# A change to a kernel

A Trainium2 kernel in Tile for eight cores. Each change is traced through the code before it is run; then its result is given, and at the end why.

## The inputs

From the reference program:

~~~python
kernel_name = 'mk_adj_resnorm_d1_adj_128_269211'
_drawn_inputs = setup_float32
def setup_float32(seed: int = 0):
    np.random.seed(seed)
    _w = jnp.asarray
    def _rec_inputs():
        import jax
        import jax.numpy as jnp
        _gk = jax.random.key(0)
        x = -9.806e-05 + 1 * jax.random.normal(jax.random.fold_in(_gk, 1), (8192, 128), jnp.float32)
        _a = jax.random.bernoulli(jax.random.fold_in(_gk, 2), 0.00390625, (8192, 8192))
        _a = jnp.logical_or(_a, jnp.eye(8192, dtype=bool))
        _af = _a.astype(jnp.float32)
        _af = _af * jax.random.uniform(jax.random.fold_in(_gk, 3), (8192, 8192), jnp.float32, 0.05, 1)
        adj = _af
        return x, adj
    x, adj = _rec_inputs()
    def _L0_gnn_setup():
        import jax, jax.numpy as jnp
        import numpy as np
        def _lap_mul(A, x):
            d = 1.0 / jnp.sqrt(jnp.sum(A, axis=-1))
            return d[:, None] * (A @ (d[:, None] * x))
        key = jax.random.key(0)
        k1, k2, k3, k4, k5, k6 = jax.random.split(key, 6)
        N, D_IN, D_OUT = (4096, 128, 128)
        x = jax.random.normal(k1, (N, D_IN), dtype=jnp.float32)
        A = jax.random.uniform(k2, (N, N), dtype=jnp.float32)
        s1 = 1.0 / np.sqrt(D_IN)
        W1 = jax.random.uniform(k3, (D_IN, D_OUT), minval=-s1, maxval=s1, dtype=jnp.float32)
        b1 = jax.random.uniform(k4, (D_OUT,), minval=-s1, maxval=s1, dtype=jnp.float32)
        W2 = jax.random.uniform(k5, (D_IN, D_OUT), minval=-s1, maxval=s1, dtype=jnp.float32)
        b2 = jax.random.uniform(k6, (D_OUT,), minval=-s1, maxval=s1, dtype=jnp.float32)
        return {'x': x, 'A': A, 'W1': W1, 'b1': b1, 'W2': W2, 'b2': b2, 'sigma': 1, 'k': 4}
    _L0_gnn_all = _L0_gnn_setup()
    _L0_gnn_in = {k: v for k, v in _L0_gnn_all.items() if k in ('W1', 'b1', 'W2', 'b2', )}
    del _L0_gnn_all
    return {
        "x": x,
        "adj": adj,
        "L0_gnn_W1": _L0_gnn_in["W1"],
        "L0_gnn_b1": _L0_gnn_in["b1"],
        "L0_gnn_W2": _L0_gnn_in["W2"],
        "L0_gnn_b2": _L0_gnn_in["b2"],
    }
def setup_float32(seed=0):
    import zlib
    import numpy as np
    out = dict(_drawn_inputs(seed))
    spreads = {}
    factors = {}
    for name, (base, spread) in spreads.items():
        noise = np.random.default_rng([zlib.crc32(name.encode()), seed]).standard_normal(out[name].shape)
        drawn = base * np.exp(spread * noise) if base else spread * noise
        out[name] = jnp.asarray(drawn.astype(out[name].dtype))
    for name, factor in factors.items():
        out[name] = (out[name] * factor).astype(out[name].dtype)
    return out
def setup_inputs():
    return {k: jnp.asarray(v).astype(jnp.bfloat16) for k, v in setup_float32(0).items()}
~~~

## The kernel

This version passes the check below.

~~~python
import concourse.bass as bass
import concourse.tile as tile
from concourse import mybir
from concourse.masks import make_identity
F32 = mybir.dt.float32
BF16 = mybir.dt.bfloat16
FP16 = mybir.dt.float16
I32 = mybir.dt.int32
U32 = mybir.dt.uint32
U16 = mybir.dt.uint16
ACTF = mybir.ActivationFunctionType
OP = mybir.AluOpType
AX = mybir.AxisListType
ET = mybir.EngineType
ALL8 = [list(range(8))]
NT = 8
PE_SUM = (1, 3, 5)
KB = 1024
A0, B0, C0, D0 = 0, 16 * KB, 32 * KB, 56 * KB
DSIZE = 14 * KB
def input_shard_spec():
    return {"adj": (("core_a", "core_b", "hbm"), None)}
def _allgather(tc, *groups, between=None):
    with tc.collective(replica_groups=ALL8, shared_outs=[o for g in groups for o, _ in g], sems=len(groups)) as cc:
        incs = []
        for recv, g in zip(cc.sems, groups):
            incs.append(sum(cc.remote_dma_broadcast_einops(o, i, remote_sem=recv, repeat="R p f -> S p R f") for o, i in g))
        if between is not None:
            between()
        for recv, g, inc in zip(cc.sems, groups, incs):
            cc.wait_inc(recv, inc, acquire=[o for o, _ in g])
def kernel(tc, ins, outs):
    nc = tc.nc
    adj, x = ins["adj"], ins["x"]
    out = outs[0]
    adj_v = adj.rearrange("(G c i q) (R g m) -> G c q g i R m", G=4, c=4, i=32, q=2, R=8, g=4, m=256)
    out_v = out.rearrange("(r g c i q) d -> c g i r (q d)", r=8, g=4, c=4, i=32, q=2)
    xt_v = x.rearrange("(r g c i q) d -> g c q i r d", r=8, g=4, c=4, i=32, q=2)
    with (
        tc.sbuf_pool(name="const", bufs=1) as cp,
        tc.sbuf_pool(name="ov", bufs=1) as ov,
        tc.psum_pool(name="ps", bufs=1) as pp,
        tc.tile_pool(name="dram", bufs=1, space=bass.MemoryType.DRAM) as dp,
    ):
        nc.scalar.preload_act_table_set("natural_log_exp_and_others")
        pid = nc.gpsimd.partition_id()
        AT = cp.tile([128, 32, 1024], U32, name="AT")
        ATb = AT[:].bitcast(BF16).rearrange("p b (i two) -> p b i two", two=2)
        xown = cp.tile([128, NT, 128], BF16, name="xown")
        xo = x[bass.ds(pid * 1024, 1024), :].rearrange("(g c i q) d -> g i c (q d)", g=4, c=4, i=32, q=2)
        ident = cp.tile([128, 128], BF16, name="ident")
        make_identity(nc, ident[:])
        ones_bf = cp.tile([128, 1], BF16, name="ones_bf")
        nc.vector.memset(ones_bf[:], 1.0)
        ones_f = cp.tile([128, 128], F32, name="ones_f")
        nc.vector.memset(ones_f[:], 1.0)
        neghalf = cp.tile([128, 128], F32, name="neghalf")
        nc.vector.memset(neghalf[:], -0.5)
        zero_bf = cp.tile([128, 512], BF16, name="zero_bf")
        nc.vector.memset(zero_bf[:], 0.0)
        ones_row = cp.tile([128, 128], BF16, name="ones_row")
        nc.vector.memset(ones_row[:], 1.0)
        lnb = cp.tile([128, 1], F32, name="lnb")
        nc.vector.memset(lnb[:], 1e-5)
        io128i = cp.tile([128, 128], I32, name="io128i")
        nc.gpsimd.iota(io128i[:], pattern=[[1, 128]], base=0, channel_multiplier=0)
        io128 = cp.tile([128, 128], BF16, name="io128")
        nc.gpsimd.tensor_copy(io128[:], io128i[:])
        pi = cp.tile([128, 1], I32, name="pi")
        nc.gpsimd.iota(pi[:], pattern=[[0, 1]], base=0, channel_multiplier=1)
        pm = cp.tile([128, 1], I32, name="pm")
        nc.vector.tensor_scalar(pm[:], pi[:], 31, None, op0=OP.bitwise_and)
        pf = cp.tile([128, 1], F32, name="pf")
        nc.vector.tensor_copy(pf[:], pm[:])
        na1 = cp.tile([128, 1], F32, name="na1")
        na2 = cp.tile([128, 1], F32, name="na2")
        nc.vector.tensor_scalar(na1[:], pf[:], 1.0, -1.0, op0=OP.is_ge, op1=OP.mult)
        nc.vector.tensor_scalar(na2[:], pf[:], 2.0, -1.0, op0=OP.is_ge, op1=OP.mult)
        qb = cp.tile([128, 4, 8], I32, name="qb")
        for q in range(4):
            nc.gpsimd.iota(qb[:, q, :], pattern=[[0, 8]], base=(q % 2) * 4096 + 512 * (q // 2), channel_multiplier=0)
        for g in range(4):
            nc.gpsimd.dma_start(out=xown[32 * g:32 * g + 32].rearrange("p (c q) d -> p c (q d)", q=2), in_=xo[g])
        W1 = cp.tile([128, 128], BF16, name="W1")
        W2 = cp.tile([128, 128], BF16, name="W2")
        b1c = cp.tile([128, 1], BF16, name="b1c")
        b1f = cp.tile([128, 1], F32, name="b1f")
        b2r = cp.tile([128, 128], BF16, name="b2r")
        nc.gpsimd.dma_start(out=W1[:], in_=ins["L0_gnn_W1"][:, :])
        nc.gpsimd.dma_start(out=W2[:], in_=ins["L0_gnn_W2"][:, :])
        nc.gpsimd.dma_start(out=b1c[:], in_=ins["L0_gnn_b1"].rearrange("(p o) -> p o", o=1))
        nc.gpsimd.dma_start(out=b2r[:], in_=ins["L0_gnn_b2"].rearrange("(o d) -> o d", o=1).to_broadcast([128, 128]))
        rsum = cp.tile([128, NT], F32, name="rsum")
        zT = cp.tile([128, 1024], BF16, name="zT")
        nbias = cp.tile([128, NT], F32, name="nbias")
        eps = cp.tile([128, NT], F32, name="eps")
        d2v = cp.tile([128, NT], F32, name="d2v")
        idx = cp.tile([128, NT, 4], U32, name="idx")
        Sall = cp.tile([128, NT, 4], F32, name="Sall")
        acc = [pp.tile([128, 512], F32, name=f"acc{h}") for h in range(2)]
        def wk(name):
            return pp.tile([128, 1024], F32, name=name, tag="wk", bufs=3)
        def zero_acc(a):
            for h in range(2):
                nc.tensor.matmul(a[h][:], ones_row[:], zero_bf[:], start=True, stop=False)
        def inv_sqrt(dst, src, bias=0.0):
            nc.scalar.activation(dst, src, ACTF.Ln, bias=bias)
            nc.scalar.activation(dst, dst, ACTF.Exp, scale=-0.5)
        def a_block(R, s, u, v):
            return ATb[:, R * 4 + s // 2, u:v, s % 2]
        zall = [ov.tile([128, 8, 512], BF16, name=f"zall{h}", offset=A0 + 8 * KB * h) for h in range(2)]
        y1 = [ov.tile([128, 8, 128], BF16, name=f"y1_{t}", offset=B0 + 2 * KB * t) for t in range(NT)]
        sel = ov.tile([128, 32], F32, name="sel", offset=D0 + 6 * KB)
        dbc = [ov.tile([128, 512], F32, name=f"dbc{h}", offset=D0 + 2 * KB * h) for h in range(2)]
        hT = ov.tile([128, 1024], BF16, name="hT", offset=D0 + 4 * KB)
        nc.vector.tensor_scalar(sel[:], io128[:, 0:32], pf[:], None, op0=OP.is_equal)
        def product1(piece, u, v, last=False):
            for r in range(8):
                nc.tensor.matmul(acc[u // 512][:, u % 512:(v - 1) % 512 + 1], y1[piece][:, r, :], a_block(r, piece, u, v), start=False, stop=last and r == 7)
        def prod_cols(piece, n):
            product1(piece, 0, min(n * 128, 512))
            if n > 4:
                product1(piece, 512, n * 128)
        with tc.manual_schedule(engines={ET.PE, ET.Activation, ET.DVE, ET.Pool}):
            zero_acc(acc)
            junk = ov.tile([128, 2048], BF16, name="junk", offset=A0 + 8 * KB)
            junk2 = ov.tile([128, 2048], BF16, name="junk2", offset=A0 + 12 * KB)
            dg = [ov.tile([128, 4, 128], F32, name=f"dg{h}", offset=D0 + 10 * KB + 2 * KB * h) for h in range(2)]
            def dbc_mm(h, a, b):
                dps = wk("dps")
                nc.tensor.matmul(dps[:, a * 128:b * 128], ones_f[:], dg[h][:, a:b, :].rearrange("p a b -> p (a b)"), start=True, stop=True)
                nc.vector.tensor_copy(dbc[h][:, a * 128:b * 128], dps[:, a * 128:b * 128])
            rps = [None] * NT
            def dchain(t):
                dt_ = ov.tile([128, 1], F32, name=f"d_{t}", offset=D0 + 8 * KB + 512 + 32 * t)
                inv_sqrt(dt_[:], rps[t][:, 0:1])
                ysrc = ov.tile([128, 128], BF16, name=f"ysrc{t}", offset=D0 + 9 * KB + 256 * (t % 2))
                nc.scalar.activation(ysrc[:], xown[:, t, :], ACTF.Copy, scale=dt_[:])
                def mk_dg():
                    nc.gpsimd.tensor_scalar(dg[t // 4][:, t % 4, :], ident[:], dt_[:], None, op0=OP.mult)
                    if t == NT - 1:
                        fill_key(2)
                nc.scalar.activation(rsum[:, t:t + 1], rps[t][:, 0:1], ACTF.Copy)
                if t == NT - 1:
                    fill_key(1)
                _allgather(tc, [(y1[t][:], ysrc[:])], between=mk_dg)
            keys = [None] * 3
            def fill_key(k):
                keys[k] = ov.tile([128, 2048], F32, name=f"key{k}", offset=C0 + 8 * KB * k)
                nc.gpsimd.iota(keys[k][:].bitcast(I32), pattern=[[1024, 4], [1, 512]], base=0, channel_multiplier=0)
            for t in range(NT):
                part = ov.tile([128, 4], F32, name=f"part{t}", offset=D0 + 8 * KB + 32 * t)
                for G in range(4):
                    n = t * 4 + G
                    stg = ov.tile([128, 2048], BF16, name=f"stg{n}", offset=C0 + 4 * KB * (n % 6))
                    for g in range(4):
                        nc.sync.dma_start(out=stg[32 * g:32 * g + 32, :].rearrange("p (r m) -> p r m", r=8),
                                          in_=adj_v[G, t // 2, t % 2, g])
                    i0 = t * 128 + G * 32
                    if G == 3:
                        nc.vector.tensor_scalar(junk2[:], stg[:], 1.0, 0.0, op0=OP.mult, op1=OP.add, accum_out=part[:, G:G + 1])
                    nc.vector.transpose(AT[:, :, i0:i0 + 32], stg[:].bitcast(U32).rearrange("p (c i) -> p c i", i=32))
                    if G < 2 or (G == 2 and t not in PE_SUM):
                        nc.scalar.activation(junk[:], stg[:], ACTF.Copy, accum_out=part[:, G:G + 1])
                    if G == 0 and t > 0:
                        dchain(t - 1)
                rps[t] = wk("rp")
                if t in PE_SUM:
                    for b in range(64):
                        nc.tensor.matmul(rps[t][64:96, 0:1], ATb[:, b // 2, t * 128 + 64:t * 128 + 96, b % 2], ones_bf[:],
                                         start=(b == 0), stop=(b == 63))
                for G in range(4):
                    if G != 2 or t not in PE_SUM:
                        nc.tensor.matmul(rps[t][32 * G:32 * G + 32, 0:1], sel[:], part[:, G:G + 1], start=True, stop=True)
                if t == NT - 1:
                    dchain(t)
                for pc in range(t - 1):
                    product1(pc, t * 128, (t + 1) * 128)
                if t == 6:
                    dbc_mm(0, 0, 4)
                if 0 < t < NT - 1:
                    prod_cols(t - 1, t + 1)
            def prod_half(piece, h, r0=0, r1=8):
                for r in range(r0, r1):
                    nc.tensor.matmul(acc[h][:], y1[piece][:, r, :], a_block(r, piece, h * 512, h * 512 + 512),
                                     start=False, stop=piece == NT - 1 and r == 7)
            prod_half(6, 0)
            dbc_mm(1, 0, 4)
            prod_half(7, 0)
            nc.vector.tensor_copy(b1f[:], b1c[:])
            augall = [ov.tile([128, 8, 512], BF16, name=f"augall{h}", offset=B0 + 8 * KB * h) for h in range(2)]
            zp, sp, zsq, zl = [None] * 2, [None] * 2, [None] * 2, [None] * 2
            def z_a(h):
                sl = slice(h * 512, (h + 1) * 512)
                nc.vector.tensor_mul(hT[:, sl], acc[h][:], dbc[h][:])
                zp[h] = wk("zp")
                nc.tensor.matmul(zp[h][:, :512], W1[:], hT[:, sl], start=True, stop=True)
                zl[h] = ov.tile([128, 512], F32, name=f"zl{h}", offset=D0 + 6 * KB + 2 * KB * h)
                nc.scalar.activation(zl[h][:], zp[h][:, :512], ACTF.Identity, bias=b1f[:])
                nc.vector.scalar_tensor_tensor(zT[:, sl], zl[h][:], 0.1, zl[h][:], op0=OP.mult, op1=OP.max)
                zsq[h] = ov.tile([128, 512], F32, name=f"zsq{h}", offset=D0 + 2 * KB * h)
                nc.scalar.activation(zsq[h][:], zT[:, sl], ACTF.Square)
            def z_b(h):
                sl = slice(h * 512, (h + 1) * 512)
                sp[h] = wk("sp")
                nc.tensor.matmul(sp[h][:, :512], neghalf[:], zsq[h][:], start=True, stop=True)
                hi = ov.tile([128, 512], BF16, name=f"hi{h}", offset=D0 + 10 * KB)
                nc.scalar.activation(hi[:], sp[h][:, :512], ACTF.Copy)
                u = ov.tile([128, 512], F32, name=f"u{h}", offset=D0 + 6 * KB + 2 * KB * h)
                nc.vector.scalar_tensor_tensor(u[:], hi[:], na1[:], sp[h][:, :512], op0=OP.mult, op1=OP.add)
                mid = ov.tile([128, 512], BF16, name=f"mid{h}", offset=D0 + 11 * KB)
                nc.vector.tensor_copy(mid[:], u[:])
                aug = ov.tile([128, 512], BF16, name=f"aug{h}", offset=D0 + 12 * KB + KB * h)
                nc.vector.scalar_tensor_tensor(aug[:], mid[:], na2[:], u[:], op0=OP.mult, op1=OP.add)
                _allgather(tc, [(zall[h][:], zT[:, sl])],
                           [(augall[h][32 * g:32 * g + 3], aug[32 * g:32 * g + 3, :]) for g in range(4)])
            def z_c(h):
                bp = wk("bp")
                for k in range(4):
                    nc.tensor.matmul(bp[:, k:k + 1], zsq[h][:, k * 128:(k + 1) * 128], ones_f[:, 0:1], start=True, stop=True)
                nc.vector.tensor_scalar(nbias[:, 4 * h:4 * h + 4], bp[:, 0:4], -(1.0 + 2.0 ** -19), -(2.0 ** -13), op0=OP.mult, op1=OP.add)
                nc.vector.tensor_scalar(eps[:, 4 * h:4 * h + 4], bp[:, 0:4], -(2.0 ** -19), -(2.0 ** -13) + 1e-10, op0=OP.mult, op1=OP.add)
            z_a(0)
            fill_key(0)
            prod_half(6, 1)
            z_b(0)
            prod_half(7, 1)
            z_c(0)
            z_a(1)
            z_b(1)
            z_c(1)
            xtab = dp.tile([8, 8, 128, 128], BF16, name="xtab")
            xtf = xtab[:].rearrange("r s p d -> (r s p) d")
            for c in range(4):
                for q in range(2):
                    for g in range(4):
                        nc.sync.dma_start(out=xtab[:, 2 * c + q, 32 * g:32 * g + 32, :].rearrange("r p d -> p r d"),
                                          in_=xt_v[g, c, q])
            acc2 = [pp.tile([128, 512], F32, name=f"acc{h}") for h in range(2)]
            zero_acc(acc2)
            y2 = [None] * NT
            xg = [[None] * 4 for _ in range(NT)]
            dead = AT[:, 0:32:4, :].bitcast(BF16)
            afb = [None] * NT
            def product2(n, last=False):
                s, k = n // 4, n % 4
                for r in (2 * k, 2 * k + 1):
                    for hh in range(2):
                        nc.tensor.matmul(acc2[hh][:], y2[s][:, r, :],
                                         a_block(r, s, hh * 512, (hh + 1) * 512), start=False, stop=False)
            def small(t, cand):
                o = D0 + 13 * KB
                nc.vector.tensor_tensor(cand[:].bitcast(I32), cand[:].bitcast(I32), qb[:].rearrange("p a b -> p (a b)"), op=OP.bitwise_or)
                top = ov.tile([128, 8], F32, name=f"top{t}", offset=o + 256 + 32 * (t % 2))
                nc.vector.max(out=top[:], in_=cand[:])
                tv = top[:].bitcast(U16).rearrange("p (n two) -> p n two", two=2)
                tk = top[:].bitcast(FP16).rearrange("p (n two) -> p n two", two=2)
                dd = ov.tile([128, 4], F32, name=f"dd{t}", offset=o + 320 + 32 * (t % 2))
                nc.vector.tensor_scalar(dd[:], tk[:, 0:4, 1], -1.0, eps[:, t:t + 1], op0=OP.mult, op1=OP.add)
                nc.vector.tensor_scalar(dd[:], dd[:], 1e-10, 131072.0, op0=OP.max, op1=OP.min)
                nc.vector.tensor_copy(idx[:, t, :], tv[:, 0:4, 0])
                ab = ov.tile([128, 2, 4], I32, name=f"ab{t}", offset=o + 448 + 32 * (t % 2))
                nc.vector.tensor_scalar(ab[:, 0, :], idx[:, t, :].bitcast(I32), 127, None, op0=OP.bitwise_and)
                nc.vector.tensor_scalar(ab[:, 1, :], idx[:, t, :].bitcast(I32), 7, None, op0=OP.logical_shift_right)
                afb[t] = ov.tile([128, 2, 4], F32, name=f"afb{t}", offset=o + 512 + 32 * t)
                nc.gpsimd.tensor_copy(afb[t][:], ab[:])
                return dd
            def chain(t, dd):
                o = D0 + 13 * KB
                nc.scalar.activation(dd[:], dd[:], ACTF.Ln)
                nc.scalar.activation(dd[:], dd[:], ACTF.Exp, scale=0.5)
                ssum = ov.tile([128, 1], F32, name=f"ssum{t}", offset=o + 384 + 32 * (t % 2))
                nc.scalar.activation(Sall[:, t, :], dd[:], ACTF.Exp, scale=-0.5, accum_out=ssum[:])
                nc.scalar.activation(d2v[:, t:t + 1], rsum[:, t:t + 1], ACTF.Ln, bias=ssum[:])
                nc.scalar.activation(d2v[:, t:t + 1], d2v[:, t:t + 1], ACTF.Exp, scale=-0.5)
                ysrc = ov.tile([128, 128], BF16, name=f"ysrc2{t}", offset=D0 + 12 * KB + 256 * (t % 2))
                nc.scalar.activation(ysrc[:], xown[:, t, :], ACTF.Copy, scale=d2v[:, t:t + 1])
                y2[t] = ov.tile([128, 8, 128], BF16, name=f"y2_{t}", offset=D0 + 2 * KB * (t % 2))
                groups = [[(y2[t][:], ysrc[:])]]
                if t == NT - 1:
                    d2b = cp.tile([128, NT], BF16, name="d2b")
                    nc.scalar.activation(d2b[:], d2v[:], ACTF.Copy)
                    groups.insert(0, [(D[:], d2b[:])])
                def gathers(ks=range(4)):
                    for k in ks:
                        xg[t][k] = ov.tile([128, 128], BF16, name=f"xg{t}{k}", offset=D0 + 4 * KB + 256 * (t * 4 + k))
                        nc.gpsimd.indirect_dma_start(out=xg[t][k][:], out_offset=None, in_=xtf,
                                                     in_offset=bass.IndirectOffsetOnAxis(ap=idx[:, t, k:k + 1], axis=0))
                if t < NT - 1:
                    _allgather(tc, *groups, between=gathers)
                else:
                    _allgather(tc, *groups, between=lambda: gathers((0, 1)))
                    gathers((2, 3))
            def onehots(t, eng):
                oa = dead[:, 3, (t % 4) * 512:(t % 4) * 512 + 512].rearrange("p (k a) -> p k a", a=128)
                for k in range(4):
                    eng.tensor_scalar(oa[:, k, :], io128[:], afb[t][:, 0, k:k + 1], None, op0=OP.is_equal)
            def weighted_b(t):
                ob = dead[:, 2, t * 256:t * 256 + 256].rearrange("p (k b) -> p k b", b=64)
                for k in range(4):
                    nc.vector.tensor_scalar(ob[:, k, :], io128[:, 0:64], afb[t][:, 1, k:k + 1], Sall[:, t, k:k + 1],
                                            op0=OP.is_equal, op1=OP.mult)
            def ohaT(t):
                return dead[:, t // 4, (t % 4) * 512:(t % 4) * 512 + 512]
            def onehot_t(t):
                oa = dead[:, 3, (t % 4) * 512:(t % 4) * 512 + 512]
                tp = wk("tp")
                tb = tp[:].bitcast(BF16)
                for k in range(4):
                    nc.tensor.transpose(tb[:, k * 128:(k + 1) * 128], oa[:, k * 128:(k + 1) * 128], ident[:])
                nc.scalar.activation(ohaT(t), tb[:, 0:512], ACTF.Copy)
            D = cp.tile([128, 8, NT], BF16, name="D")
            LAG = 9
            seq = [(0, 0), (0, 1), (1, 0), (1, 1), (0, 2), (0, 3), (1, 2), (1, 3)]
            seq += [(t, q) for t in range(2, NT) for q in range(4)]
            OH_BUILD = {17: 0, 18: 1, 21: 2, 23: 3, 25: 4, 28: 5}
            OH_TURN = {21: 0, 22: 1, 25: 2, 27: 3, 29: 4}
            cands = {}
            due = {}
            for n, (t, q) in enumerate(seq):
                if q == 0:
                    cands[t] = ov.tile([128, 32], F32, name=f"cand{t}", offset=D0 + 13 * KB + 128 * (t % 2))
                h = q // 2
                key = keys[(n + 1) % 3]
                kv = key[:].bitcast(FP16).rearrange("p (n two) -> p n two", two=2)
                lhs = zT[:, t * 128:(t + 1) * 128]
                kps = [wk("kp") for _ in range(2)]
                for s in range(4):
                    R = (q % 2) * 4 + s
                    nc.tensor.matmul(kps[s // 2][:, (s % 2) * 512:(s % 2) * 512 + 512], lhs, zall[h][:, R, :], start=True, stop=False)
                for s in range(4):
                    R = (q % 2) * 4 + s
                    nc.tensor.matmul(kps[s // 2][:, (s % 2) * 512:(s % 2) * 512 + 512], ones_row[32 * s:32 * s + 3, :],
                                     augall[h][32 * s:32 * s + 3, R, :], start=False, stop=True)
                if n >= LAG:
                    product2(n - LAG)
                for m in range(2):
                    nc.scalar.activation(kv[:, m * 1024:(m + 1) * 1024, 1], kps[m][:],
                                         ACTF.Identity, scale=2.0, bias=nbias[:, t:t + 1])
                nc.vector.max(out=cands[t][:, q * 8:(q + 1) * 8], in_=key[:])
                if n in due:
                    chain(*due.pop(n))
                if n in OH_BUILD:
                    onehots(OH_BUILD[n], nc.gpsimd)
                if n in OH_TURN:
                    onehot_t(OH_TURN[n])
                if q == 3:
                    due[n + 2] = (t, small(t, cands[t]))
            for v in list(due.values()):
                chain(*v)
            for t in (NT - 2, NT - 1):
                onehots(t, nc.vector)
            for t in range(NT):
                weighted_b(t)
            for t in range(5, NT):
                onehot_t(t)
            for n in range(32 - LAG, 28):
                product2(n)
            xb = ov.tile([128, NT, 128], BF16, name="xb", offset=B0)
            nc.gpsimd.tensor_add(xb[:], xown[:], b2r[:].unsqueeze(1).to_broadcast([128, NT, 128]))
            w = ov.tile([128, 32], F32, name="w", offset=B0 + 2 * KB)
            for hf in range(2):
                gp = wk("gp")
                for n in range(16):
                    t, k = 4 * hf + n // 4, n % 4
                    nc.tensor.matmul(gp[:, n * 64:(n + 1) * 64], ohaT(t)[:, k * 128:(k + 1) * 128],
                                     D[:].rearrange("p r s -> p (r s)"), start=True, stop=True)
                tmp = ov.tile([128, 16, 64], F32, name=f"tmp{hf}", offset=A0 + 4 * KB * hf)
                nc.vector.tensor_mul(tmp[:].rearrange("p n b -> p (n b)"), gp[:], dead[:, 2, hf * 1024:(hf + 1) * 1024])
                nc.vector.reduce_sum(w[:, 16 * hf:16 * hf + 16], tmp[:], axis=AX.X)
            for n in range(28, 32):
                product2(n)
            h2 = ov.tile([128, 1024], BF16, name="h2", offset=B0 + 3 * KB)
            for t in range(NT):
                for k in range(4):
                    n = 4 * t + k
                    dS = ov.tile([128, 128], BF16, name=f"dS{n}", offset=A0 + 8 * KB + 256 * n)
                    nc.vector.tensor_scalar(dS[:], ident[:], w[:, n:n + 1], None, op0=OP.mult)
                    nc.tensor.matmul(acc2[t // 4][:, t % 4 * 128:t % 4 * 128 + 128], xg[t][k][:], dS[:],
                                     start=False, stop=(k == 3 and t % 4 == 3))
            for g in range(4):
                sl = slice(g * 256, g * 256 + 256)
                nc.scalar.activation(h2[:, sl], acc2[g // 2][:, g % 2 * 256:g % 2 * 256 + 256], ACTF.Copy)
            for g in range(4):
                og = ov.tile([128, 2, 128], BF16, name=f"og{g}", offset=B0 + 5 * KB + 512 * g)
                mv = ov.tile([128, 2, 2], F32, name=f"mv{g}", offset=B0 + 7 * KB + 32 * g)
                rstd = ov.tile([128, 2], F32, name=f"rstd{g}", offset=B0 + 7 * KB + 256 + 32 * g)
                op_ = wk("op")
                rr = [ov.tile([128, 128], F32, name=f"rr{g}{s}", offset=B0 + 8 * KB + 512 * (2 * g + s)) for s in range(2)]
                for s in range(2):
                    t = 2 * g + s
                    nc.tensor.matmul(op_[:, s * 128:s * 128 + 128], h2[:, t * 128:(t + 1) * 128], W2[:], start=True, stop=True)
                    nc.vector.scalar_tensor_tensor(rr[s][:], op_[:, s * 128:s * 128 + 128], d2v[:, t:t + 1], xb[:, t, :], op0=OP.mult, op1=OP.add)
                    st = ov.tile([128, 6], F32, name=f"st{t}", offset=B0 + 7 * KB + 512 + 32 * t)
                    nc.vector.bn_stats(st[:], rr[s][:])
                    nc.vector.bn_aggr(mv[:, s, :], st[:])
                inv_sqrt(rstd[:], mv[:, :, 1], bias=lnb[:])
                for s in range(2):
                    nc.vector.tensor_scalar(og[:, s, :], rr[s][:], mv[:, s, 0:1], rstd[:, s:s + 1], op0=OP.subtract, op1=OP.mult)
                oall = ov.tile([128, 8, 256], BF16, name=f"oall{g}", offset=C0 + 4 * KB * g)
                _allgather(tc, [(oall[:], og[:].rearrange("p a b -> p (a b)"))])
                for gg in range(4):
                    nc.sync.dma_start(out=out_v[g, gg], in_=oall[32 * gg:32 * gg + 32])
~~~

## The check

Each version is built for the chip and then run in the instruction-level simulator with its race detector on. The run must end, and the outputs must be finite and agree with the reference within bounds. A version can fail by a data race, a semaphore race, a deadlock, NaN or inf, wrong values, a read of memory that it has not written, or a refusal by the build. The simulator fills memory that was never written with NaN and refuses most reads of bytes that still belong to an earlier tile. Tile gives a tile its slot at its first write; tiles of one tag take their slots in the order in which the code first writes them, while other ready work may be reordered; a deadlock over slots is found when the kernel is built.

## Change 1, to the kernel above

~~~diff
--- before.py
+++ after.py
@@ -121,7 +121,7 @@
             product1(piece, 0, min(n * 128, 512))
             if n > 4:
                 product1(piece, 512, n * 128)
-        with tc.manual_schedule(engines={ET.PE, ET.Activation, ET.DVE, ET.Pool}):
+        with tc.manual_schedule(engines={ET.PE, ET.Activation, ET.DVE, ET.Pool, ET.SP}):
             zero_acc(acc)
             junk = ov.tile([128, 2048], BF16, name="junk", offset=A0 + 8 * KB)
             junk2 = ov.tile([128, 2048], BF16, name="junk2", offset=A0 + 12 * KB)
@@ -174,7 +174,7 @@
                         nc.tensor.matmul(rps[t][32 * G:32 * G + 32, 0:1], sel[:], part[:, G:G + 1], start=True, stop=True)
                 if t == NT - 1:
                     dchain(t)
-                for pc in range(t - 1):
+                for pc in range(t - 1 if t < NT - 1 else 3):
                     product1(pc, t * 128, (t + 1) * 128)
                 if t == 6:
                     dbc_mm(0, 0, 4)
@@ -198,10 +198,10 @@
                 zl[h] = ov.tile([128, 512], F32, name=f"zl{h}", offset=D0 + 6 * KB + 2 * KB * h)
                 nc.scalar.activation(zl[h][:], zp[h][:, :512], ACTF.Identity, bias=b1f[:])
                 nc.vector.scalar_tensor_tensor(zT[:, sl], zl[h][:], 0.1, zl[h][:], op0=OP.mult, op1=OP.max)
+            def z_b(h):
+                sl = slice(h * 512, (h + 1) * 512)
                 zsq[h] = ov.tile([128, 512], F32, name=f"zsq{h}", offset=D0 + 2 * KB * h)
                 nc.scalar.activation(zsq[h][:], zT[:, sl], ACTF.Square)
-            def z_b(h):
-                sl = slice(h * 512, (h + 1) * 512)
                 sp[h] = wk("sp")
                 nc.tensor.matmul(sp[h][:, :512], neghalf[:], zsq[h][:], start=True, stop=True)
                 hi = ov.tile([128, 512], BF16, name=f"hi{h}", offset=D0 + 10 * KB)
@@ -210,32 +210,41 @@
                 nc.vector.scalar_tensor_tensor(u[:], hi[:], na1[:], sp[h][:, :512], op0=OP.mult, op1=OP.add)
                 mid = ov.tile([128, 512], BF16, name=f"mid{h}", offset=D0 + 11 * KB)
                 nc.vector.tensor_copy(mid[:], u[:])
-                aug = ov.tile([128, 512], BF16, name=f"aug{h}", offset=D0 + 12 * KB + KB * h)
-                nc.vector.scalar_tensor_tensor(aug[:], mid[:], na2[:], u[:], op0=OP.mult, op1=OP.add)
+                aug[h] = ov.tile([128, 512], BF16, name=f"aug{h}", offset=D0 + 12 * KB + KB * h)
+                nc.vector.scalar_tensor_tensor(aug[h][:], mid[:], na2[:], u[:], op0=OP.mult, op1=OP.add)
                 _allgather(tc, [(zall[h][:], zT[:, sl])],
-                           [(augall[h][32 * g:32 * g + 3], aug[32 * g:32 * g + 3, :]) for g in range(4)])
+                           [(augall[h][32 * g:32 * g + 3], aug[h][32 * g:32 * g + 3, :]) for g in range(4)])
             def z_c(h):
                 bp = wk("bp")
                 for k in range(4):
-                    nc.tensor.matmul(bp[:, k:k + 1], zsq[h][:, k * 128:(k + 1) * 128], ones_f[:, 0:1], start=True, stop=True)
-                nc.vector.tensor_scalar(nbias[:, 4 * h:4 * h + 4], bp[:, 0:4], -(1.0 + 2.0 ** -19), -(2.0 ** -13), op0=OP.mult, op1=OP.add)
-                nc.vector.tensor_scalar(eps[:, 4 * h:4 * h + 4], bp[:, 0:4], -(2.0 ** -19), -(2.0 ** -13) + 1e-10, op0=OP.mult, op1=OP.add)
+                    nc.tensor.matmul(bp[:, k:k + 1], aug[h][0:3, k * 128:(k + 1) * 128], ones_row[0:3, 0:1], start=True, stop=True)
+                nc.vector.tensor_scalar(nbias[:, 4 * h:4 * h + 4], bp[:, 0:4], 2.0 + 2.0 ** -18, -(2.0 ** -13), op0=OP.mult, op1=OP.add)
+                nc.vector.tensor_scalar(eps[:, 4 * h:4 * h + 4], bp[:, 0:4], 2.0 ** -18, -(2.0 ** -13) + 1e-10, op0=OP.mult, op1=OP.add)
+            aug = [None] * 2
             z_a(0)
             fill_key(0)
-            prod_half(6, 1)
+            for pc in range(3, 6):
+                product1(pc, 7 * 128, 8 * 128)
+            prod_half(6, 1, 0, 4)
             z_b(0)
+            prod_half(6, 1, 4, 8)
             prod_half(7, 1)
+            z_a(1)
             z_c(0)
-            z_a(1)
-            z_b(1)
-            z_c(1)
             xtab = dp.tile([8, 8, 128, 128], BF16, name="xtab")
             xtf = xtab[:].rearrange("r s p d -> (r s p) d")
-            for c in range(4):
-                for q in range(2):
-                    for g in range(4):
-                        nc.sync.dma_start(out=xtab[:, 2 * c + q, 32 * g:32 * g + 32, :].rearrange("r p d -> p r d"),
-                                          in_=xt_v[g, c, q])
+            def build_table(after):
+                first = None
+                for c in range(4):
+                    for q in range(2):
+                        for g in range(4):
+                            d = nc.sync.dma_start(out=xtab[:, 2 * c + q, 32 * g:32 * g + 32, :].rearrange("r p d -> p r d"),
+                                                  in_=xt_v[g, c, q])
+                            if first is None:
+                                first = d
+                                tc.add_manual_dep(d.ins, after.ins.name,
+                                                  mybir.DependencyInfo(mybir.DependencyClass.Sync, mybir.DependencyReason.DATA),
+                                                  reason="exchange of z first")
             acc2 = [pp.tile([128, 512], F32, name=f"acc{h}") for h in range(2)]
             zero_acc(acc2)
             y2 = [None] * NT
@@ -310,12 +319,12 @@
                     nc.tensor.transpose(tb[:, k * 128:(k + 1) * 128], oa[:, k * 128:(k + 1) * 128], ident[:])
                 nc.scalar.activation(ohaT(t), tb[:, 0:512], ACTF.Copy)
             D = cp.tile([128, 8, NT], BF16, name="D")
-            LAG = 9
             seq = [(0, 0), (0, 1), (1, 0), (1, 1), (0, 2), (0, 3), (1, 2), (1, 3)]
             seq += [(t, q) for t in range(2, NT) for q in range(4)]
             OH_BUILD = {17: 0, 18: 1, 21: 2, 23: 3, 25: 4, 28: 5}
             OH_TURN = {21: 0, 22: 1, 25: 2, 27: 3, 29: 4}
             cands = {}
+            unit = 0
             due = {}
             for n, (t, q) in enumerate(seq):
                 if q == 0:
@@ -332,12 +341,20 @@
                     R = (q % 2) * 4 + s
                     nc.tensor.matmul(kps[s // 2][:, (s % 2) * 512:(s % 2) * 512 + 512], ones_row[32 * s:32 * s + 3, :],
                                      augall[h][32 * s:32 * s + 3, R, :], start=False, stop=True)
-                if n >= LAG:
-                    product2(n - LAG)
+                if n >= 12:
+                    m = (n - 10) // 4
+                    for _ in range(1 + (m <= 3 and (n - 10) % 4 == 0)):
+                        product2(unit)
+                        unit += 1
                 for m in range(2):
                     nc.scalar.activation(kv[:, m * 1024:(m + 1) * 1024, 1], kps[m][:],
                                          ACTF.Identity, scale=2.0, bias=nbias[:, t:t + 1])
-                nc.vector.max(out=cands[t][:, q * 8:(q + 1) * 8], in_=key[:])
+                mx = nc.vector.max(out=cands[t][:, q * 8:(q + 1) * 8], in_=key[:])
+                if n == 0:
+                    z_b(1)
+                if n == 2:
+                    z_c(1)
+                    build_table(mx)
                 if n in due:
                     chain(*due.pop(n))
                 if n in OH_BUILD:
@@ -354,7 +371,7 @@
                 weighted_b(t)
             for t in range(5, NT):
                 onehot_t(t)
-            for n in range(32 - LAG, 28):
+            for n in range(unit, 28):
                 product2(n)
             xb = ov.tile([128, NT, 128], BF16, name="xb", offset=B0)
             nc.gpsimd.tensor_add(xb[:], xown[:], b2r[:].unsqueeze(1).to_broadcast([128, NT, 128]))
~~~

### Trace

1. Hunks in order.
 - `ET.SP` joins the manual schedule, so the sync queue also follows code order.
 - At t=7 the loop runs `product1` for pieces 0..2 instead of 0..5 (acc[1], columns 896..1023).
 - `zsq[h]` (D0+2KB*h) and its Square move from `z_a` to `z_b`.
 - `aug` becomes a list, with offset D0+12KB+KB*h unchanged. `z_c` multiplies `aug[h][0:3]` by `ones_row[0:3, 0:1]` with new constants.
 - The order of `z_a`, `z_b`, `z_c` and the products changes, and `z_b(1)`, `z_c(1)` leave the prologue.
 - The table DMAs move into `build_table(after)`, with a manual dependency.
 - `LAG` gives way to a counter `unit`. `z_b(1)` runs after the max of n=0; `z_c(1)` and `build_table(mx)` run after the max of n=2.
 - The tail loop starts at `unit`.

2. Delayed products: are any lost, or read after `y1` is overwritten? At t=7 pieces 0,1,2 run, and later `for pc in range(3, 6)` gives 3,4,5 for columns 896..1023. Piece 6 for acc[1] is split 0..4 and 4..8, and piece 7 follows with stop at r=7. All eight pieces are present. `augall[0]` covers B0..B0+8KB, that is `y1` 0..3. Piece 3 is last read before `z_b(0)`, so its owner is finished in code order. `augall[1]` covers `y1` 4..7, all used before `z_a(1)`. `z_a(0)` reads only acc[0], complete after `prod_half(7, 0)`. This hunk holds.

3. Does the moved `zsq` collide with `dbc`? `zsq0` is at D0..2KB over `dbc0`, whose reader is `tensor_mul` in `z_a(0)`, earlier. `zsq1` is at D0+2KB over `dbc1`, read in `z_a(1)`, also earlier than `z_b(1)`. `zl1` and `u1` share D0+8KB; `zl1` is last read in `z_a(1)`. No clash.

4. Is the arithmetic of the new `z_c` right? With pf=0, na1=na2=0, so aug row 0 is bf16(sp). Row 1 has na1=-1, na2=0: bf16(sp-hi). Row 2 has both -1: sp-hi-mid. The three add to sp = -0.5|z|² nearly exactly. The old bp was |z|², with factor -(1+2^-19); now -0.5|z|²·(2+2^-18) equals the same. For eps, 2^-18·(-0.5|z|²) = -2^-19|z|², also the same. Both operands are bf16, both start at partition 0 with three rows, and the output is one fp32 column in a wk tile. Legal.

5. Inputs for the early search. Units n=0..3 have q in 0,1, hence h=0: they use `zall[0]`, `augall[0]`, nbias columns 0 and 1 and `zT` tiles 0 and 1, all ready from `z_b(0)` and `z_c(0)`. h=1 is first used at n=4, after `z_b(1)` is traced at n=0. Tiles t=4..7 need nbias columns 4..7 much later than n=2. Data order is sound.

6. What bytes does `z_b(1)` take now that it runs inside the loop? `aug1` sits at D0+12KB+1KB = D0+13KB, 512 bf16 = 1024 bytes, so D0+13KB..D0+14KB. The loop has `cands[t] = ov.tile([128, 32], F32, ... offset=D0+13 * KB + 128 * (t % 2))`: `cand0` is D0+13KB..+128, `cand1` is +128..+256. Both lie inside `aug1`. Formerly `aug1` was finished before the loop's first max. By hand now:
 - n=0, (0,0): the max writes `cand0` columns 0..7, first write, so `cand0` owns the bytes.
 - Then `z_b(1)`: DVE writes `aug1`, first write, over the same bytes.
 - n=1, (0,1): max writes `cand0` columns 8..15.
 - n=2, (1,0): max first-writes `cand1`, also in `aug1`; then `z_c(1)` reads `aug1`.
 - n=4 and n=5: max writes `cand0` columns 16..31, then `small(0)` ORs and reads all 32 columns.

7. What does that order demand? `aug1` may begin only when `cand0` is released, and the release follows every accessor, the last being `nc.vector.max(out=top[:], in_=cand[:])` in `small(0)` at n=5. All those accessors are DVE instructions placed after the write of `aug1` in the DVE queue, and `ET.DVE` is in the manual schedule, so they cannot be moved ahead. The DVE head waits for its own later instructions. A second loop closes it too: n=4 needs `zall[1]` and `augall[1]`, which the exchange of `aug1` produces, and n=4 must run before `cand0` is released. No reordering satisfies both. If ownership were not enforced, `aug1` would overwrite the candidates of q=0, so the selection would be wrong anyway.

8. The `cand1` side: its first write at n=2 needs `aug1` released by the `z_c(1)` matmuls, later in code but on PE. Those wait only for a wk slot, freed by ACT reads ahead of the max. That one alone would clear.

9. Counter `unit`: n=12,13 give 0,1; n=14 gives 2,3; n=15,16,17 give 4,5,6; n=18 gives 7,8; n=22 gives 12,13; n=31 ends with 22, so `unit`=23, equal to 32-9. Each s has its `chain` earlier (chain 0 at 7, 1 at 9, 2 at 13, 3 at 17, 4 at 21, 5 at 25). But `y2[2]` shares D0 with `y2[0]` and is claimed at n=13, while units 2 and 3 still read `y2[0]` at n=14. The PE readers do not need `y2[2]`, so Pool's exchange waits for PE rather than forming a visible circle. Which engines carry the waits of `tc.collective` is not printed; this point stays secondary.

10. `build_table(mx)`: the first DMA waits on the max of n=2, and the others follow on SP in code order. The gathers start at chain(0), n=7, and depend on the table tile. The SP queue has no earlier entry that needs them, so this adds no circle.

11. Weighing: the earliest and schedule-independent fault is `aug1` against `cand0` at D0+13KB, a slot wait with its release behind it on the same in-order DVE queue. Since slot deadlocks are found when the kernel is built, the forecast is a deadlock at build. Less likely shapes of the same fault are a refused read of another tile's bytes or wrong values.

Verdict before the run: it deadlocks (chance of passing: 4 in 100).

### Result

The version deadlocked.

~~~text
concourse.bass_interp.DeadlockException: Deadlock detected!
Tile aug1_1095 (needed by I-1096, InstTensorScalarPtr from kernel.py::214) is waiting for a slot of tag 'offset=70656 bytes=1024 bufs=1 align_bytes=32' of pool 'ov' (bufs=1); live tiles on the bytes of that tag's free slots: cand0_1071.
If tiles on the same bytes must be live at the same time, give one of them other bytes, for example with offset= or a larger ring window.
Core 0, ins I-1100, InstRemoteDMABroadcastHostgenTriggerAnt from kernel.py::27 deadlocked waiting for instruction I-1096, InstTensorScalarPtr from kernel.py::214 to complete in instruction I-1100
Core 0, ins I-1101, InstRemoteDMABroadcastHostgenTriggerAnt from kernel.py::27 deadlocked waiting for instruction I-1096, InstTensorScalarPtr from kernel.py::214 to complete in instruction I-1101
Core 0, ins I-1101, InstRemoteDMABroadcastHostgenTriggerAnt from kernel.py::27 deadlocked waiting for instruction I-1100, InstRemoteDMABroadcastHostgenTriggerAnt from kernel.py::27 to start in instruction I-1101
Core 0, ins I-1102, InstRemoteDMABroadcastHostgenTriggerAnt from kernel.py::27 deadlocked waiting for instruction I-1101, InstRemoteDMABroadcastHostgenTriggerAnt from kernel.py::27 to start in instruction I-1102
Core 0, ins I-1104, InstRemoteWaitInc from kernel.py::31 deadlocked waiting for instruction I-1103, InstRemoteDMABroadcastHostgenTriggerAnt from kernel.py::27 to start in instruction I-1104
Core 0, ins I-1105, InstRemoteWaitInc from kernels/tile_own_755
~~~

## Trying a fix

Steps 6 and 7 found it: the message's offset=70656 bytes=1024 is D0+13KB, where `aug1` waits for live `cand0`, whose last reader follows on DVE. `aug1` needs bytes free of `cand0`; the dead first half of `hT`, D0+4KB, supplies them and keeps the new order.

~~~diff
--- before.py
+++ after.py
@@ -211,5 +211,5 @@
                 mid = ov.tile([128, 512], BF16, name=f"mid{h}", offset=D0 + 11 * KB)
                 nc.vector.tensor_copy(mid[:], u[:])
-                aug[h] = ov.tile([128, 512], BF16, name=f"aug{h}", offset=D0 + 12 * KB + KB * h)
+                aug[h] = ov.tile([128, 512], BF16, name=f"aug{h}", offset=D0 + 12 * KB - 8 * KB * h)
                 nc.vector.scalar_tensor_tensor(aug[h][:], mid[:], na2[:], u[:], op0=OP.mult, op1=OP.add)
                 _allgather(tc, [(zall[h][:], zT[:, sl])],
~~~

`aug1` takes D0+4KB to D0+5KB. `hT` is last read by the matmul of `z_a(1)`, before the loop, and `xg00` to `xg03` claim the kilobyte at n=7, after `z_c(1)` at n=2 and the send. No circle remains there. `aug0` stays apart. The remaining risk is `y2[2]`, claimed at n=13 while PE reads `y2[0]` until n=14; PE can get there without Pool. The new manual dependency is also untested. Chance of passing: 85 in 100.

The patched version passed the check.

The run confirms that `aug1` at `D0 + 4 * KB` ends the deadlock; the patched version was not run on a chip. The patch cures the fault and keeps the loop order of change 1. It adds a wait: `xg00` to `xg03` now also wait for `aug1`'s broadcasts; `aug1` already followed the last reader of `hT` through its data. The `y2[2]` reuse and the manual dependency passed with the rest; no run tested them alone.

## Why change 1 failed

The rule that decides is Tile's: a slot is free only when every accessor of its live tile is done. The message shows it in the wait of `aug1` on a live tile. In the kernel before change 1 the bytes of `cand0` lay inside those of `aug1` as well, but `z_b(1)` and its exchange came before the loop, so `aug1` owned them first and nothing that it waited for stood behind it on DVE.

On a chip. The build stops while the instructions are being ordered, so no program exists and nothing reaches a chip.

The trace in hindsight. Steps 6 and 7 decided it: the shared bytes at `D0 + 13 * KB`, then a release behind the waiter on DVE.

Step 5 is loose in "all ready from": the first half of `zT` is written in `z_a(0)`, which still comes before the loop, so its conclusion stands.

Step 7 says too much in "All those accessors": the max of n=0, which first writes `cand0`, stands before the write of `aug1`; only the later ones stand behind it, and one is enough to close the cycle. In its second loop only `augall[1]` is filled from `aug1`; `zall[1]` is filled from `zT`. The need of n=4 for `augall[1]` is enough for that loop.

Step 8 is false in "Those wait only for a wk slot": the `z_c(1)` matmuls also read `aug[1]`, so they wait for its DVE write; and `aug1` is released by its four broadcasts too, not by those matmuls alone.

Step 9 left a doubt about `y2[2]` over `y2[0]`, resting on unprinted collective internals. Its counts recompute (23 units by n=31). The patched version keeps those lines and was built, so no slot cycle arises there.

To carry over. When a producer is moved into a loop, list every tile whose bytes overlap those of the tiles it writes, and check which one is first written before it; an earlier owner with any accessor that must come after the producer, by the order of a queue or through the data it makes, closes a cycle.
